# Two-layer dense-adjacency graph network with layer norms, 5120 nodes

A Trainium2 kernel in raw Bass, and a series of changes to it. Each change is traced through the code, then its result is given.

The first layer walks the adjacency in 20 column blocks of 10 units: the sync engine loads units into ten `nat` slots, the scalar engine copies a rounded high part into `ring`, and GpSimd subtracts to get the low part. The tensor engine accumulates each block in `sum_t`, `turn_t` and `t_split` turn and split that sum into `th`, and `turn_unit` transposes every unit so that `keep_high` and `keep_low` can store its two parts in `kept`. One block later `sum_h` multiplies `th` with `kept`: units 0, 2, 4 and 6 accumulate in PSUM banks 0 to 3, and the other six pass through bank `ACC` into `hT` by `add_h`. Before and during block 0 a software pipeline over five groups computes `h0` and the operand `eg`; after the last block come the other layer norms and the second-layer product over row groups. Every engine has its own instruction stream, and only the named semaphores order one engine against another.

## The inputs

The reference program's inputs, by name, type and shape:

~~~text
x: float32 [5120, 64]
adj: float32 [5120, 5120]
L0_gnn_W_u: float32 [64, 64]
L0_gnn_diag_u: float32 [2048]
L0_gnn_par_u: float32 [2]
L0_gnn_W_i: float32 [64, 64]
L0_gnn_diag_i: float32 [3072]
L0_gnn_par_i: float32 [2]
L0_gnn_ln_gamma: float32 [64]
L0_gnn_ln_beta: float32 [64]
L1_gnn_W: float32 [64, 128]
~~~

## The kernel

This version passes the check below.

~~~python
from contextlib import ExitStack
import concourse.bass as bass
from concourse import mybir
F32 = mybir.dt.float32
F32R = mybir.dt.float32r
BF16 = mybir.dt.bfloat16
ALU = mybir.AluOpType
ACT = mybir.ActivationFunctionType
AX = mybir.AxisListType
P = 128
N = 5120
D = 64
EPS = 1e-5
NT = N // P
BANK = 512
W = 256
CB = W // P
NB = N // W
Y = BANK // P
NU = NT // Y
SLOTS = 10
G = BANK // D
NG = NT // G
UT = 2048 // P
WUI = 0
WBD = WUI + 4 * D
DIAG = WBD + 4 * D
PAR = DIAG + NT
GAM = PAR + 4
BET = GAM + D
SMALL = BET + D
IN_PSUM = [0, 2, 4, 6]
IN_SBUF = [g for g in range(NU) if g not in IN_PSUM]
NS = len(IN_SBUF)
RES = NB - 1
BU = NB - 1
assert NU % SLOTS == 0 and NB % SLOTS == 0 and NU % 2 == 0 and BU % 2 == 1
def build(nc, x, units, units_T, small, out):
    with ExitStack() as ctx:
        def sb(name, shape, dt=F32):
            return ctx.enter_context(nc.sbuf_tensor(name, shape, dt))
        def sem(name):
            return ctx.enter_context(nc.semaphore(name))
        kept = sb("kept", [P, 2, CB, N], F32R)
        nat = sb("nat", [P, SLOTS, Y * W])
        ring = sb("ring", [P, 4, 2, BANK], F32R)
        eg = sb("eg", [P, NT, 2, D], F32R)
        hT = sb("hT", [P, N])
        xr = sb("xr", [P, NT, D])
        tT = sb("tT", [P, W])
        th = sb("th", [P, CB, 2, D], F32R)
        yT = sb("yT", [P, BANK])
        ident = sb("ident", [P, P])
        twoid = sb("twoid", [P, D])
        zeros = sb("zeros", [P, BANK], BF16)
        degp = sb("degp", [P, NT, NB])
        rdeg = sb("rdeg", [P, 3, NT])
        coef = sb("coef", [P, NT])
        parp = sb("parp", [P, 2])
        sm = sb("sm", [P, SMALL])
        eps = sb("eps", [P, 1])
        first = sb("first", [P, 1])
        fb = sb("fb", [P, 2, G, D])
        fT = sb("fT", [P, G // 2, P])
        st = sb("st", [P, 4, G, 6])
        mv = sb("mv", [P, 4, G, 2])
        sd = sb("sd", [P, 4, G])
        rs = sb("rs", [P, 4, G])
        nm = sb("nm", [P, 2, G])
        wui = sm[:, WUI:WBD].rearrange("p (w h d) -> p w h d", w=2, h=2)
        wbd = sm[:, WBD:DIAG].rearrange("p (h m) -> p h m", h=2)
        par = sm[:, PAR:GAM].rearrange("p (w n) -> p w n", w=2)
        gam, bet = sm[:, GAM:BET], sm[:, BET:SMALL]
        h0 = hT[:, 0:NT * D].rearrange("p (k d) -> p k d", d=D)
        hn = hT[:].rearrange("p (c q) -> p c q", c=NG)[:, :, 0:G * D]
        hn = hn.rearrange("p c (y d) -> p c y d", d=D)
        ps = ctx.enter_context(nc.psum_tensor("ps", [P, 8 * BANK], F32))
        ACC, TB, TR = 4, 5, 6
        YG, HB, FB = 2, 5, 7
        BACC, BFIN = 0, 6
        def bank(b, n=BANK):
            return ps[:, b * BANK:b * BANK + n]
        def tiles(b, n=G):
            return bank(b, n * D).rearrange("p (y d) -> p y d", d=D)
        yg = ps[:, YG * BANK:(YG + 2) * BANK].rearrange("p (y m d) -> p y m d", m=2, d=D)
        x_landed = [sem(f"x_landed{g}") for g in range(NG)]
        small_landed = sem("small_landed")
        landed = [sem(f"landed{s}") for s in range(SLOTS)]
        stored = sem("stored")
        consts = sem("consts")
        vec = sem("vec")
        pool_own = sem("pool_own")
        h0_var = sem("h0_var")
        h0_sd = sem("h0_sd")
        h0_ready = sem("h0_ready")
        h0_T = sem("h0_T")
        h0T_ready = sem("h0T_ready")
        hw_done = sem("hw_done")
        ef_ready = sem("ef_ready")
        eh_ready = sem("eh_ready")
        e_ready = sem("e_ready")
        xrb_ready = sem("xrb_ready")
        nat_h = sem("nat_h")
        nat_l = sem("nat_l")
        t_summed = sem("t_summed")
        t_copied = sem("t_copied")
        t_turned = sem("t_turned")
        t_high = sem("t_high")
        t_ready = sem("t_ready")
        h_summed = sem("h_summed")
        h_added = sem("h_added")
        h_copied = sem("h_copied")
        piece_T = sem("piece_T")
        piece_h = [sem(f"piece_h{c}") for c in range(CB)]
        piece_l = sem("piece_l")
        h_turned = sem("h_turned")
        hn_var = sem("hn_var")
        hn_sd = sem("hn_sd")
        h_centred = sem("h_centred")
        x2_ready = sem("x2_ready")
        x2_var = sem("x2_var")
        x2_sd = sem("x2_sd")
        x2_rs = sem("x2_rs")
        f_ready = sem("f_ready")
        f_T = sem("f_T")
        fT_ready = sem("fT_ready")
        y_done = sem("y_done")
        gh_ready = sem("gh_ready")
        g_ready = sem("g_ready")
        b_h = sem("b_h")
        b_l = [sem(f"b_l{c}") for c in range(CB)]
        b_used = sem("b_used")
        y_summed = sem("y_summed")
        y_copied = sem("y_copied")
        y_turned = sem("y_turned")
        y_scaled = sem("y_scaled")
        final = sem("final")
        block = ctx.enter_context(nc.Block())
        def landed_a(i, g):
            return (i * (NU // SLOTS) + g // SLOTS + 1) * 16
        def landed_b(r, u):
            per = NB // SLOTS - (u % SLOTS == SLOTS - 1)
            return (NB * NU // SLOTS + r * per + u // SLOTS + 1) * 16
        def rows_of(dram, n):
            return dram[n * P:(n + 1) * P, :] if isinstance(n, int) else dram[bass.ds(n * P, P), :]
        def parts(u, c):
            return ring[:, u % 2 * CB + c]
        def b_units(s):
            us = [u for u in range((s - 2) * 4, (s - 1) * 4) if 0 <= u < BU]
            return [us[n:n + 1] for n in range(4)]
        def h_units(s):
            return range(Y + 4 * s, min(Y + 4 * s + 4, NU))
        def row_groups(engine, steps):
            with engine.Fori(0, (NU - 2) // 2) as m:
                steps(2 * m + 1, 1)
                steps(2 * m + 2, 0)
            steps(NU - 1, 1)
        @block.sync
        def _(sp):
            def load_x(g):
                sp.dma_start(xr[:, g * G:(g + 1) * G, :], x[:, g * G:(g + 1) * G, :]).then_inc(x_landed[g], 16)
            def load_a(i, g):
                if not (isinstance(i, int) and i == 0 and g < SLOTS):
                    sp.wait_ge(piece_T, (i * NU + g - SLOTS + 1) * CB)
                sp.dma_start(nat[:, g % SLOTS], rows_of(units, i * NU + g)).then_inc(landed[g % SLOTS], 16)
            def load_b(r, u):
                if isinstance(r, int) and r == 0 and u < SLOTS:
                    sp.wait_ge(piece_T, (NB * NU + u - SLOTS + 1) * CB)
                else:
                    back = SLOTS if u >= SLOTS else BU if u == SLOTS - 1 else BU - SLOTS
                    for c in range(CB):
                        sp.wait_ge(b_l[c], r * BU + u - back + 1)
                sp.dma_start(nat[:, u % SLOTS], rows_of(units_T, r * BU + u)).then_inc(landed[u % SLOTS], 16)
            load_x(0)
            sp.dma_start(sm[:], small).then_inc(small_landed, 16)
            load_a(0, 0)
            load_x(1)
            load_a(0, 1)
            load_x(2)
            load_a(0, 2)
            load_x(3)
            load_a(0, 3)
            load_x(4)
            for g in range(4, NU):
                load_a(0, g)
            with sp.Fori(1, NB) as i:
                for g in range(NU):
                    load_a(i, g)
            for u in range(BU):
                load_b(0, u)
            with sp.Fori(1, NU) as r:
                for u in range(BU):
                    load_b(r, u)
        @block.gpsimd
        def _(pool):
            nc.gpsimd.memset(ident[:], 0.0).then_inc(pool_own, 1)
            nc.gpsimd.memset(twoid[:], 0.0).then_inc(pool_own, 1)
            nc.gpsimd.memset(zeros[:], 0.0).then_inc(consts, 1)
            nc.gpsimd.memset(eps[:], EPS).then_inc(consts, 1)
            pool.wait_ge(pool_own, 2)
            nc.gpsimd.affine_select(out=ident[:], in_=ident[:], compare_op=ALU.not_equal, fill=1.0, base=0,
                                    pattern=[[-1, P]], channel_multiplier=1).then_inc(consts, 1)
            nc.gpsimd.affine_select(out=twoid[:], in_=twoid[:], compare_op=ALU.not_equal, fill=1.0, base=0,
                                    pattern=[[-1, D]], channel_multiplier=1).then_inc(pool_own, 1)
            pool.wait_ge(pool_own, 3)
            nc.gpsimd.affine_select(out=twoid[:], in_=twoid[:], compare_op=ALU.not_equal, fill=1.0, base=-D,
                                    pattern=[[-1, D]], channel_multiplier=1).then_inc(consts, 1)
            own = 3
            def low(i, g):
                for p in range(2):
                    pool.wait_ge(nat_h, (i * NU + g) * 2 + p + 1)
                    a = (2 * g + p) % 4
                    nc.gpsimd.tensor_tensor(ring[:, a, 1, :],
                                            nat[:, g % SLOTS, p * BANK:(p + 1) * BANK],
                                            ring[:, a, 0, :].bitcast(F32),
                                            ALU.subtract).then_inc(nat_l, 1)
            low(0, 0)
            low(0, 1)
            for n in range(2, 2 * NU):
                low(n // NU, n % NU)
            with pool.Fori(2, NB) as i:
                for g in range(NU):
                    low(i, g)
            pool.wait_ge(xrb_ready, NG)
            pool.wait_ge(small_landed, 16)
            def b_low(u):
                pool.wait_ge(b_h, u * CB + 2)
                nc.gpsimd.tensor_tensor(parts(u, 1)[:, 1, :], nat[:, u % SLOTS, BANK:2 * BANK],
                                        parts(u, 1)[:, 0, :].bitcast(F32), ALU.subtract).then_inc(b_l[1], 1)
            for s in range(NG + 2):
                first, *others = b_units(s)
                for u in first:
                    b_low(u)
                if s < NG:
                    ks = slice(s * G, s * G + G)
                    pool.wait_ge(h_centred, s + 1)
                    nc.gpsimd.tensor_tensor(hn[:, s], hn[:, s], rs[:, s % 2, :].unsqueeze(2).to_broadcast([P, G, D]),
                                            ALU.mult).then_inc(pool_own, 1)
                    pool.wait_ge(pool_own, own + 1)
                    nc.gpsimd.tensor_tensor(hn[:, s], hn[:, s], gam.unsqueeze(1).to_broadcast([P, G, D]),
                                            ALU.mult).then_inc(pool_own, 1)
                    own += 2
                    pool.wait_ge(pool_own, own)
                    nc.gpsimd.tensor_tensor(xr[:, ks, :], xr[:, ks, :], hn[:, s], ALU.add).then_inc(x2_ready, 1)
                for us in others:
                    for u in us:
                        b_low(u)
        @block.tensor
        def _(pe):
            pe.wait_ge(consts, 4)
            pe.wait_ge(small_landed, 16)
            def h0_turn(g):
                pe.wait_ge(h0_ready, g + 1)
                if g >= 1:
                    pe.wait_ge(h0T_ready, g)
                for y in range(G // 2):
                    mm = nc.tensor.transpose(bank(2)[:, y * P:(y + 1) * P], h0[:, g * G + 2 * y:g * G + 2 * y + 2, :],
                                             ident[:])
                mm.then_inc(h0_T, 1)
            def h0_w(g):
                pe.wait_ge(h0T_ready, g + 1)
                if g >= 1:
                    pe.wait_ge(ef_ready, g)
                who = 0 if g * G < UT else 1
                for y in range(G):
                    mm = nc.tensor.matmul(bank(3)[:, y * D:(y + 1) * D], fT[:, y // 2, :], wui[:, who, y % 2, :],
                                          start=True, stop=True)
                mm.then_inc(hw_done, 1)
            def sum_t(i, g):
                n = i * NU + g
                if g == 0 and not (isinstance(i, int) and i == 0):
                    pe.wait_ge(t_copied, i)
                for y in range(Y):
                    if y % 2 == 0:
                        pe.wait_ge(nat_l, n * 2 + y // 2 + 1)
                    a = (2 * g + y // 2) % 4
                    for s in range(2):
                        mm = nc.tensor.matmul(bank(TB, W), eg[:, g * Y + y, :, :], ring[:, a, s, (y % 2) * W:(y % 2 + 1) * W],
                                              start=(g == 0 and y == 0 and s == 0),
                                              stop=(g == NU - 1 and y == Y - 1 and s == 1), skip_group_check=True)
                mm.then_inc(t_summed, 1)
            def turn_t(i):
                pe.wait_ge(t_copied, i + 1)
                if not (isinstance(i, int) and i == 0):
                    pe.wait_ge(h_added, i * NS)
                for c in range(CB):
                    mm = nc.tensor.matmul(bank(ACC)[:, c * D:(c + 1) * D], tT[:, c * P:(c + 1) * P], twoid[:],
                                          start=True, stop=True)
                mm.then_inc(t_turned, 1)
            def sum_h(i, g):
                n = i * NU + g
                pe.wait_ge(piece_l, (n + 1) * CB)
                if g == 0:
                    pe.wait_ge(t_ready, i + 1)
                if g in IN_PSUM:
                    to = bank(IN_PSUM.index(g))
                else:
                    to = bank(ACC)
                    if IN_SBUF.index(g) > 0:
                        pe.wait_ge(h_added, i * NS + IN_SBUF.index(g))
                for c in range(CB):
                    for s in range(2):
                        mm = nc.tensor.matmul(to, th[:, c, :, :], kept[:, s, c, g * BANK:(g + 1) * BANK],
                                              start=(g in IN_SBUF and c == 0 and s == 0),
                                              stop=(g in IN_SBUF and c == CB - 1 and s == 1), skip_group_check=True)
                mm.then_inc(h_summed, 1)
            def turn_unit(i, g):
                n = i * NU + g
                for c in range(CB):
                    if not (isinstance(i, int) and n == 0):
                        pe.wait_ge(piece_l, (n - 1) * CB + c + 1)
                    for y in range(Y):
                        mm = nc.tensor.transpose(bank(TR + c)[:, y * P:(y + 1) * P],
                                                 nat[:, g % SLOTS, y * W + c * P:y * W + (c + 1) * P], ident[:])
                    mm.then_inc(piece_T, 1)
            def block_steps(i):
                for g in range(NU):
                    sum_t(i, g)
                    sum_h(i - 1, g)
                    turn_unit(i, g)
                turn_t(i)
            for g in range(2):
                h0_turn(g)
                h0_w(g)
            for k in range(NG):
                pe.wait_ge(e_ready, k + 1)
                sum_t(0, 2 * k)
                if k + 2 < NG:
                    h0_turn(k + 2)
                turn_unit(0, 2 * k)
                if k + 2 < NG:
                    h0_w(k + 2)
                sum_t(0, 2 * k + 1)
                turn_unit(0, 2 * k + 1)
            turn_t(0)
            pe.wait_ge(ef_ready, NG)
            for b in range(len(IN_PSUM)):
                nc.tensor.matmul(bank(b), zeros[:, 0:P], zeros[:], start=True, stop=False, skip_group_check=True)
            with pe.Fori(1, NB) as i:
                block_steps(i)
            def turn_h(c):
                units = range((c + 1) * G // Y)
                pe.wait_ge(h_copied, len([g for g in units if g in IN_PSUM]))
                pe.wait_ge(h_added, (NB - 1) * NS + len([g for g in units if g in IN_SBUF]))
                if c >= 2:
                    pe.wait_ge(h_centred, c - 1)
                elif c == 1:
                    pe.wait_ge(piece_l, NB * NU * CB)
                for y in range(G):
                    k = c * G + y
                    mm = nc.tensor.matmul(bank(HB + c % 2)[:, y * D:(y + 1) * D], hT[:, k * P:(k + 1) * P], twoid[:],
                                          start=True, stop=True)
                mm.then_inc(h_turned, 1)
            def f_turn(c):
                pe.wait_ge(f_ready, c + 1)
                if c >= 1:
                    pe.wait_ge(fT_ready, c)
                for y in range(G // 2):
                    mm = nc.tensor.transpose(bank(FB)[:, y * P:(y + 1) * P], fb[:, c % 2, 2 * y:2 * y + 2, :], ident[:])
                mm.then_inc(f_T, 1)
            def f_w(c):
                pe.wait_ge(fT_ready, c + 1)
                if c >= 1:
                    pe.wait_ge(g_ready, c)
                else:
                    pe.wait_ge(h_copied, len(IN_PSUM))
                for y in range(G):
                    mm = nc.tensor.matmul(ps[:, YG * BANK + y * P:YG * BANK + (y + 1) * P], fT[:, y // 2, :],
                                          wbd[:, y % 2, :], start=True, stop=True)
                mm.then_inc(y_done, 1)
            def b_sum(r, u, odd=0):
                for c in range(CB):
                    pe.wait_ge(b_l[c], r * BU + u + 1)
                    for s in range(2):
                        mm = nc.tensor.matmul(bank(BACC + odd), eg[:, u * CB + c, :, :], parts(u + odd, c)[:, s, :],
                                              start=(u == 0 and c == 0 and s == 0), stop=False,
                                              skip_group_check=True)
                    mm.then_inc(b_used, 1)
            def b_kept(r, odd=0):
                for c in range(CB):
                    for s in range(2):
                        rows = slice(r * BANK, (r + 1) * BANK) if isinstance(r, int) else bass.ds(r * BANK, BANK)
                        mm = nc.tensor.matmul(bank(BACC + odd), eg[:, RES * CB + c, :, :], kept[:, s, c, rows],
                                              start=False, stop=(c == CB - 1 and s == 1), skip_group_check=True)
                mm.then_inc(y_summed, 1)
            def b_finish(r):
                pe.wait_ge(y_copied, r + 1)
                if not (isinstance(r, int) and r == 0):
                    pe.wait_ge(y_scaled, r)
                for y in range(Y):
                    mm = nc.tensor.matmul(bank(BFIN)[:, y * D:(y + 1) * D], yT[:, y * P:(y + 1) * P], twoid[:],
                                          start=True, stop=True)
                mm.then_inc(y_turned, 1)
            for g in range(Y):
                sum_h(NB - 1, g)
            turn_h(0)
            turn_h(1)
            for s in range(NG + 2):
                b = b_units(s)
                if b[0]:
                    pe.wait_ge(g_ready, s - 1)
                for u in b[0]:
                    b_sum(0, u)
                for g in h_units(s):
                    sum_h(NB - 1, g)
                if 0 <= s - 1 < NG:
                    f_turn(s - 1)
                if s + 2 < NG:
                    turn_h(s + 2)
                if 0 <= s - 1 < NG:
                    f_w(s - 1)
                for u in b[1] + b[2] + b[3]:
                    b_sum(0, u)
            b_kept(0)
            def group_steps(r, odd):
                for u in range(BU):
                    b_sum(r, u, odd)
                    if u == 3:
                        b_finish(r - 1)
                b_kept(r, odd)
            row_groups(pe, group_steps)
            b_finish(NU - 1)
        @block.scalar
        def _(act):
            act.wait_ge(consts, 4)
            def h0_std(g):
                act.wait_ge(h0_var, g + 1)
                nc.scalar.activation(sd[:, g % 2, :], mv[:, g % 2, :, 1], ACT.Sqrt, bias=eps[:]).then_inc(h0_sd, 1)
            def h0T_copy(g):
                act.wait_ge(h0_T, g + 1)
                if g >= 1:
                    act.wait_ge(hw_done, g)
                nc.scalar.copy(fT[:], bank(2).rearrange("p (y r) -> p y r", r=P)).then_inc(h0T_ready, 1)
            def e_high(g):
                act.wait_ge(ef_ready, g + 1)
                nc.scalar.copy(eg[:, g * G:(g + 1) * G, 0, :], fb[:, g % 2, :, :]).then_inc(eh_ready, 1)
            def high(i, g):
                act.wait_ge(landed[g % SLOTS], landed_a(i, g))
                if not (isinstance(i, int) and i == 0 and g < 2):
                    act.wait_ge(t_summed, i * NU + g - 1)
                for y in range(Y):
                    a = (2 * g + y // 2) % 4
                    ins = nc.scalar.activation(ring[:, a, 0, (y % 2) * W:(y % 2 + 1) * W], nat[:, g % SLOTS, y * W:(y + 1) * W],
                                               ACT.Copy, accum_out=degp[:, g * Y + y, bass.ds(i, 1)])
                    if y % 2 == 1:
                        ins.then_inc(nat_h, 1)
            def keep_high(i, g):
                for c in range(0 if isinstance(i, int) and i == 0 else 1, CB):
                    act.wait_ge(piece_T, (i * NU + g) * CB + c + 1)
                    nc.scalar.copy(kept[:, 0, c, g * BANK:(g + 1) * BANK], bank(TR + c)).then_inc(piece_h[c], 1)
            def copy_t(i):
                act.wait_ge(t_summed, (i + 1) * NU)
                if not (isinstance(i, int) and i == 0):
                    act.wait_ge(t_turned, i)
                nc.scalar.copy(tT[:], bank(TB, W)).then_inc(t_copied, 1)
            def t_split(i):
                act.wait_ge(t_turned, i + 1)
                nc.scalar.copy(th[:, :, 0, :], tiles(ACC, CB)).then_inc(t_high, 1)
            def block_steps(i, more=True):
                for g in range(NU):
                    if g < NU - 2:
                        high(i, g + 2)
                    elif more:
                        high(i + 1, g + 2 - NU)
                    if g == NU - 1:
                        copy_t(i)
                    keep_high(i, g)
                t_split(i)
            nc.scalar.activation(first[:], eps[:], ACT.Sqrt)
            h0_std(0)
            h0_std(1)
            h0T_copy(0)
            high(0, 0)
            h0_std(2)
            high(0, 1)
            h0T_copy(1)
            e_high(0)
            h0_std(3)
            e_high(1)
            for k in range(NG):
                if k + 2 < NG:
                    h0T_copy(k + 2)
                for g in (2 * k, 2 * k + 1):
                    high(*((0, g + 2) if g < NU - 2 else (1, g + 2 - NU)))
                    if g == NU - 1:
                        copy_t(0)
                    keep_high(0, g)
                if k + 2 < NG:
                    e_high(k + 2)
                if k + 4 < NG:
                    h0_std(k + 4)
            t_split(0)
            with act.Fori(1, NB - 1) as i:
                block_steps(i)
            block_steps(NB - 1, more=False)
            def copy_h(g):
                act.wait_ge(h_summed, (NB - 1) * NU + g + 1)
                nc.scalar.copy(hT[:, g * BANK:(g + 1) * BANK], bank(IN_PSUM.index(g))).then_inc(h_copied, 1)
            def std(c, which, have, give):
                act.wait_ge(have, c + 1)
                nc.scalar.activation(sd[:, which, :], mv[:, which, :, 1], ACT.Sqrt, bias=eps[:]).then_inc(give, 1)
            def b_high(r, u, odd=0):
                act.wait_ge(landed[u % SLOTS], landed_b(r, u))
                if isinstance(r, int) and r == 0 and u < 2:
                    act.wait_ge(t_summed, NB * NU)
                for c in range(CB):
                    if not (isinstance(r, int) and r == 0 and u < 2):
                        act.wait_ge(b_used, (r * BU + u - 2) * CB + c + 1)
                    nc.scalar.copy(parts(u + odd, c)[:, 0, :], nat[:, u % SLOTS, c * BANK:(c + 1) * BANK]
                                   ).then_inc(b_h, 1)
            def make_f(c):
                act.wait_ge(x2_rs, c + 1)
                if c >= 2:
                    act.wait_ge(f_T, c - 1)
                for y in range(G):
                    a = nc.scalar.activation(fb[:, c % 2, y, :], xr[:, c * G + y, :], ACT.Relu,
                                             bias=nm[:, c % 2, y:y + 1], scale=rs[:, 2 + c % 2, y:y + 1])
                a.then_inc(f_ready, 1)
            for g in range(Y):
                if g in IN_PSUM:
                    copy_h(g)
            std(0, 0, hn_var, hn_sd)
            for s in range(NG + 2):
                b = b_units(s)
                for u in b[0]:
                    b_high(0, u)
                if 0 <= s - 1 < NG:
                    make_f(s - 1)
                for g in h_units(s):
                    if g in IN_PSUM:
                        copy_h(g)
                for u in b[1]:
                    b_high(0, u)
                if s + 1 < NG:
                    std(s + 1, (s + 1) % 2, hn_var, hn_sd)
                if 0 <= s - 1 < NG:
                    act.wait_ge(f_T, s)
                    if s > 1:
                        act.wait_ge(y_done, s - 1)
                    nc.scalar.copy(fT[:], bank(FB).rearrange("p (y r) -> p y r", r=P)).then_inc(fT_ready, 1)
                for u in b[2]:
                    b_high(0, u)
                if s < NG:
                    std(s, 2 + s % 2, x2_var, x2_sd)
                if 0 <= s - 1 < NG:
                    act.wait_ge(y_done, s)
                    nc.scalar.copy(eg[:, (s - 1) * G:s * G, 0, :], yg[:, :, 1, :]).then_inc(gh_ready, 1)
                for u in b[3]:
                    b_high(0, u)
            def copy_y(r, odd):
                act.wait_ge(y_summed, r + 1)
                if not (isinstance(r, int) and r == 0):
                    act.wait_ge(y_turned, r)
                nc.scalar.copy(yT[:], bank(BACC + odd)).then_inc(y_copied, 1)
            def store(r):
                act.wait_ge(final, r + 1)
                ks = slice(r * Y, (r + 1) * Y) if isinstance(r, int) else bass.ds(r * Y, Y)
                act.dma_start(out[:, ks, :], xr[:, ks, :]).then_inc(stored, 16)
            def group_steps(r, odd):
                for u in range(BU):
                    b_high(r, u, odd)
                    if u == 1:
                        copy_y(r - 1, 1 - odd)
                    if u == 12:
                        store(r - 1)
            row_groups(act, group_steps)
            copy_y(NU - 1, 1)
            store(NU - 1)
            act.wait_ge(stored, 16 * NU)
        @block.vector
        def _(dve):
            own = [0]
            def link(ins):
                own[0] += 1
                ins.then_inc(vec, 1)
                dve.wait_ge(vec, own[0])
            def moments(src, which, give):
                for y in range(G):
                    ins = nc.vector.bn_stats(st[:, which, y, :], src[:, y, :])
                link(ins)
                for y in range(G):
                    ins = nc.vector.bn_aggr(mv[:, which, y, :], st[:, which, y, :])
                ins.then_inc(give, 1)
            def reciprocal(which, have, c):
                dve.wait_ge(have, c + 1)
                link(nc.vector.reciprocal(rs[:, which, :], sd[:, which, :]))
            def h0_moments(g):
                dve.wait_ge(x_landed[g], 16)
                moments(xr[:, g * G:(g + 1) * G, :], g % 2, h0_var)
            def h0_normal(g):
                ks = slice(g * G, (g + 1) * G)
                mean, inv = (a.unsqueeze(2).to_broadcast([P, G, D]) for a in (mv[:, g % 2, :, 0], rs[:, g % 2, :]))
                reciprocal(g % 2, h0_sd, g)
                link(nc.vector.tensor_tensor(h0[:, ks, :], xr[:, ks, :], mean, ALU.subtract))
                nc.vector.scalar_tensor_tensor(out=h0[:, ks, :], in0=h0[:, ks, :], scalar=0.0, in1=inv,
                                               op0=ALU.max, op1=ALU.mult).then_inc(h0_ready, 1)
            def make_e(g):
                ks = slice(g * G, (g + 1) * G)
                dve.wait_ge(hw_done, g + 1)
                dve.wait_ge(h0_ready, g + 1)
                e = fb[:, g % 2, :, :]
                link(nc.vector.tensor_tensor(e, tiles(3), coef[:, ks].unsqueeze(2).to_broadcast([P, G, D]), ALU.mult))
                nc.vector.tensor_tensor(e, e, h0[:, ks, :], ALU.add).then_inc(ef_ready, 1)
            def e_low(g):
                ks = slice(g * G, (g + 1) * G)
                dve.wait_ge(ef_ready, g + 1)
                dve.wait_ge(eh_ready, g + 1)
                nc.vector.tensor_tensor(eg[:, ks, 1, :], fb[:, g % 2, :, :], eg[:, ks, 0, :].bitcast(F32), ALU.subtract
                                        ).then_inc(e_ready, 1)
            def residual(g):
                v = xr[:, g * G:(g + 1) * G, :]
                link(nc.vector.tensor_tensor(v, v, h0[:, g * G:(g + 1) * G, :], ALU.add))
                nc.vector.tensor_tensor(v, v, bet.unsqueeze(1).to_broadcast([P, G, D]), ALU.add).then_inc(xrb_ready, 1)
            def keep_low(i, g):
                to = slice(g * BANK, (g + 1) * BANK)
                for c in range(CB):
                    if c == 0 and not (isinstance(i, int) and i == 0):
                        dve.wait_ge(piece_T, (i * NU + g) * CB + 1)
                        nc.vector.tensor_copy(kept[:, 0, 0, to], bank(TR)).then_inc(piece_h[0], 1)
                    dve.wait_ge(piece_h[c], i * NU + g + 1)
                    nc.vector.tensor_tensor(kept[:, 1, c, to], bank(TR + c), kept[:, 0, c, to].bitcast(F32),
                                            ALU.subtract).then_inc(piece_l, 1)
            def add_h(i, g):
                if g not in IN_SBUF:
                    return
                dve.wait_ge(h_summed, i * NU + g + 1)
                to = hT[:, g * BANK:(g + 1) * BANK]
                if isinstance(i, int) and i == 0:
                    nc.vector.tensor_copy(to, bank(ACC)).then_inc(h_added, 1)
                else:
                    nc.vector.tensor_tensor(to, bank(ACC), to, ALU.add).then_inc(h_added, 1)
            def t_split(i):
                dve.wait_ge(t_high, i + 1)
                nc.vector.tensor_tensor(th[:, :, 1, :], tiles(ACC, CB), th[:, :, 0, :].bitcast(F32), ALU.subtract
                                        ).then_inc(t_ready, 1)
            def block_steps(i):
                for g in range(NU):
                    add_h(i - 1, g)
                    keep_low(i, g)
                t_split(i)
            h0_moments(0)
            h0_normal(0)
            h0_moments(1)
            dve.wait_ge(small_landed, 16)
            link(nc.vector.tensor_tensor(parp[:], par[:, :, 0], par[:, :, 1], ALU.mult))
            nc.vector.tensor_scalar(coef[:, 0:UT], sm[:, DIAG:DIAG + UT], parp[:, 0:1], None, ALU.mult)
            link(nc.vector.tensor_scalar(coef[:, UT:NT], sm[:, DIAG + UT:DIAG + NT], parp[:, 1:2], None, ALU.mult))
            h0_normal(1)
            h0_moments(2)
            make_e(0)
            e_low(0)
            h0_normal(2)
            make_e(1)
            h0_moments(3)
            e_low(1)
            for k in range(NG):
                keep_low(0, 2 * k)
                if k + 3 < NG:
                    h0_normal(k + 3)
                if k + 2 < NG:
                    make_e(k + 2)
                keep_low(0, 2 * k + 1)
                if k + 2 < NG:
                    e_low(k + 2)
                if k + 4 < NG:
                    h0_moments(k + 4)
                for g in ([], [], [0], [1, 2], [3, 4])[k]:
                    residual(g)
            t_split(0)
            dve.wait_ge(xrb_ready, NG)
            block_steps(1)
            with dve.Fori(2, NB) as i:
                block_steps(i)
            def b_low(r, u, odd=0):
                for c in range(1 if isinstance(r, int) and r == 0 else CB):
                    dve.wait_ge(b_h, (r * BU + u) * CB + c + 1)
                    nc.vector.tensor_tensor(parts(u + odd, c)[:, 1, :], nat[:, u % SLOTS, c * BANK:(c + 1) * BANK],
                                            parts(u + odd, c)[:, 0, :].bitcast(F32), ALU.subtract).then_inc(b_l[c], 1)
            def x2_factors(c):
                reciprocal(2 + c % 2, x2_sd, c)
                if c >= 2:
                    dve.wait_ge(f_ready, c - 1)
                nc.vector.scalar_tensor_tensor(out=nm[:, c % 2, :], in0=mv[:, 2 + c % 2, :, 0], scalar=-1.0,
                                               in1=rs[:, 2 + c % 2, :], op0=ALU.mult, op1=ALU.mult).then_inc(x2_rs, 1)
            dve.wait_ge(nat_h, NB * NU * 2)
            link(nc.vector.tensor_reduce(rdeg[:, 0, :], degp[:], AX.X, ALU.add))
            link(nc.vector.tensor_scalar(rdeg[:, 1, :], rdeg[:, 0, :], 1.0, None, ALU.add))
            link(nc.vector.reciprocal(rdeg[:, 2, :], rdeg[:, 1, :]))
            for g in range(Y):
                add_h(NB - 1, g)
            def h_moments(c):
                dve.wait_ge(h_turned, c + 1)
                moments(tiles(HB + c % 2), c % 2, hn_var)
            h_moments(0)
            for s in range(NG + 2):
                b = b_units(s)
                if s < NG:
                    reciprocal(s % 2, hn_sd, s)
                    nc.vector.tensor_tensor(hn[:, s], tiles(HB + s % 2),
                                            mv[:, s % 2, :, 0].unsqueeze(2).to_broadcast([P, G, D]),
                                            ALU.subtract).then_inc(h_centred, 1)
                for u in b[0]:
                    b_low(0, u)
                for g in h_units(s):
                    add_h(NB - 1, g)
                if s + 1 < NG:
                    h_moments(s + 1)
                for u in b[1]:
                    b_low(0, u)
                if s < NG:
                    dve.wait_ge(x2_ready, s + 1)
                    moments(xr[:, s * G:(s + 1) * G, :], 2 + s % 2, x2_var)
                for u in b[2]:
                    b_low(0, u)
                if s < NG:
                    x2_factors(s)
                if 0 <= s - 1 < NG:
                    dve.wait_ge(gh_ready, s)
                    ks = slice((s - 1) * G, s * G)
                    nc.vector.tensor_tensor(eg[:, ks, 1, :], yg[:, :, 1, :], eg[:, ks, 0, :].bitcast(F32), ALU.subtract)
                    nc.vector.tensor_tensor(xr[:, ks, :], yg[:, :, 0, :], xr[:, ks, :], ALU.add).then_inc(g_ready, 1)
                for u in b[3]:
                    b_low(0, u)
            dve.wait_ge(b_l[1], BU)
            def finish(r):
                dve.wait_ge(y_turned, r + 1)
                ks = slice(r * Y, (r + 1) * Y) if isinstance(r, int) else bass.ds(r * Y, Y)
                if not (isinstance(r, int) and r == 0):
                    dve.wait_ge(final, r)
                v = fb[:, 0, 0:Y, :]
                nc.vector.tensor_tensor(v, tiles(BFIN, Y), rdeg[:, 2, ks].unsqueeze(2).to_broadcast([P, Y, D]),
                                        ALU.mult).then_inc(y_scaled, 1)
                dve.wait_ge(y_scaled, r + 1)
                nc.vector.tensor_tensor(xr[:, ks, :], v, xr[:, ks, :], ALU.add).then_inc(final, 1)
            def group_steps(r, odd):
                for u in range(BU):
                    b_low(r, u, odd)
                    if u == 8:
                        finish(r - 1)
            row_groups(dve, group_steps)
            finish(NU - 1)
def laid_out(x, adj, L0_gnn_W_u, L0_gnn_diag_u, L0_gnn_par_u, L0_gnn_W_i, L0_gnn_diag_i, L0_gnn_par_i,
             L0_gnn_ln_gamma, L0_gnn_ln_beta, L1_gnn_W):
    import numpy as np
    adj = np.asarray(adj)
    small = np.zeros((P, SMALL), np.asarray(x).dtype)
    for n, w in enumerate((L0_gnn_W_u, L0_gnn_W_i)):
        small[0:D, WUI + 2 * n * D:WUI + (2 * n + 1) * D] = w
        small[D:P, WUI + (2 * n + 1) * D:WUI + (2 * n + 2) * D] = w
    for m in range(2):
        wt = np.asarray(L1_gnn_W)[:, m * D:(m + 1) * D].T
        small[0:D, WBD + m * D:WBD + (m + 1) * D] = wt
        small[D:P, WBD + (2 + m) * D:WBD + (3 + m) * D] = wt
    small[:, DIAG:PAR] = np.concatenate([L0_gnn_diag_u, L0_gnn_diag_i]).reshape(NT, P).T
    small[:, PAR:PAR + 2] = L0_gnn_par_u
    small[:, PAR + 2:GAM] = L0_gnn_par_i
    small[:, GAM:BET] = L0_gnn_ln_gamma
    small[:, BET:SMALL] = L0_gnn_ln_beta
    return {
        "x": np.ascontiguousarray(np.asarray(x).reshape(NT, P, D).transpose(1, 0, 2)),
        "units": np.ascontiguousarray(adj.reshape(NU, Y, P, NB, W).transpose(3, 0, 2, 1, 4)).reshape(NB * NU * P, Y * W),
        "units_T": np.ascontiguousarray(
            adj.reshape(NU, BANK, NB, CB, P)[:, :, :BU].transpose(0, 2, 4, 3, 1)).reshape(NU * BU * P, CB * BANK),
        "small": small,
    }
def kernel(**inputs):
    import numpy as _np
    import concourse.bacc as _bacc
    from concourse import mybir as _mybir
    from concourse.bass_utils import run_bass_kernel_spmd as _run
    nc = _bacc.Bacc("TRN2", target_bir_lowering=False, num_devices=1)
    arrays, args = {}, []
    for name, a in laid_out(**inputs).items():
        arrays[f"in_{name}"] = a
        args.append(nc.dram_tensor(f"in_{name}", a.shape, _mybir.dt.from_np(a.dtype), kind="ExternalInput").ap())
    args.append(nc.dram_tensor("out", (P, NT, D), _mybir.dt.float32, kind="ExternalOutput").ap())
    build(nc, *args)
    r = _run(nc, [arrays], core_ids=[0])
    out = _np.asarray(r.results[0]["out"])
    return _np.ascontiguousarray(out.transpose(1, 0, 2)).reshape(N, D)
~~~

## The check

Each version is built for the chip and then run in the instruction-level simulator with its race detector on. The run must end, and the outputs must be finite and agree with the reference within bounds. A version can fail by a data race (a PSUM bank conflict among them), a semaphore race, a deadlock, NaN or inf, wrong values, a read of memory that it has not written, or a refusal by the build. The simulator fills memory that was never written with NaN and refuses most reads of bytes that still belong to an earlier tile.

## Change 1, to the kernel above

~~~diff
--- before.py
+++ after.py
@@ -99,6 +99,7 @@
         ef_ready = sem("ef_ready")
         eh_ready = sem("eh_ready")
         e_ready = sem("e_ready")
+        xh_ready = sem("xh_ready")
         xrb_ready = sem("xrb_ready")
         nat_h = sem("nat_h")
         nat_l = sem("nat_l")
@@ -214,15 +215,22 @@
                                             nat[:, g % SLOTS, p * BANK:(p + 1) * BANK],
                                             ring[:, a, 0, :].bitcast(F32),
                                             ALU.subtract).then_inc(nat_l, 1)
+            pool.wait_ge(small_landed, 16)
             low(0, 0)
             low(0, 1)
-            for n in range(2, 2 * NU):
-                low(n // NU, n % NU)
+            for g in range(NG):
+                ks = slice(g * G, g * G + G)
+                for n in (2 * g + 2, 2 * g + 3):
+                    low(n // NU, n % NU)
+                pool.wait_ge(xh_ready, g + 1)
+                nc.gpsimd.tensor_tensor(xr[:, ks, :], xr[:, ks, :], bet.unsqueeze(1).to_broadcast([P, G, D]),
+                                        ALU.add).then_inc(xrb_ready, 1)
+            for g in range(2, NU):
+                low(1, g)
             with pool.Fori(2, NB) as i:
                 for g in range(NU):
                     low(i, g)
             pool.wait_ge(xrb_ready, NG)
-            pool.wait_ge(small_landed, 16)
             def b_low(u):
                 pool.wait_ge(b_h, u * CB + 2)
                 nc.gpsimd.tensor_tensor(parts(u, 1)[:, 1, :], nat[:, u % SLOTS, BANK:2 * BANK],
@@ -485,10 +493,10 @@
                     if g == NU - 1:
                         copy_t(0)
                     keep_high(0, g)
-                if k + 2 < NG:
-                    e_high(k + 2)
-                if k + 4 < NG:
-                    h0_std(k + 4)
+                    if g % 2 == 0 and k + 4 < NG:
+                        h0_std(k + 4)
+                    if g % 2 == 1 and k + 2 < NG:
+                        e_high(k + 2)
             t_split(0)
             with act.Fori(1, NB - 1) as i:
                 block_steps(i)
@@ -639,8 +647,8 @@
                     keep_low(i, g)
                 t_split(i)
             h0_moments(0)
+            h0_moments(1)
             h0_normal(0)
-            h0_moments(1)
             dve.wait_ge(small_landed, 16)
             link(nc.vector.tensor_tensor(parp[:], par[:, :, 0], par[:, :, 1], ALU.mult))
             nc.vector.tensor_scalar(coef[:, 0:UT], sm[:, DIAG:DIAG + UT], parp[:, 0:1], None, ALU.mult)
@@ -654,18 +662,18 @@
             h0_moments(3)
             e_low(1)
             for k in range(NG):
-                keep_low(0, 2 * k)
                 if k + 3 < NG:
                     h0_normal(k + 3)
+                if k + 4 < NG:
+                    h0_moments(k + 4)
+                keep_low(0, 2 * k)
                 if k + 2 < NG:
                     make_e(k + 2)
                 keep_low(0, 2 * k + 1)
                 if k + 2 < NG:
                     e_low(k + 2)
-                if k + 4 < NG:
-                    h0_moments(k + 4)
-                for g in ([], [], [0], [1, 2], [3, 4])[k]:
-                    residual(g)
+                ks = slice(k * G, (k + 1) * G)
+                nc.vector.tensor_tensor(xr[:, ks, :], xr[:, ks, :], h0[:, ks, :], ALU.add).then_inc(xh_ready, 1)
             t_split(0)
             dve.wait_ge(xrb_ready, NG)
             block_steps(1)
~~~

The beta add moves from the vector engine to GpSimd behind the new `xh_ready`, the first-layer moments run earlier on the vector engine, and `h0_std` and `e_high` change places on the scalar engine. Two things are to be checked: whether every `h0_var` that `h0_std(k + 4)` awaits comes without needing a later `e_high`, and whether GpSimd's `xh_ready` waits between `low` calls close no cycle.

With `NG` = 5 the test `k + 4 < NG` holds only at `k` = 0, so the one such call is `h0_std(4)`, which waits for `h0_var` at 5. Each `h0_moments` adds one. Groups 0 to 3 are counted before the vector loop, and `h0_moments(4)` stands in trip 0 behind `h0_normal(3)` and ahead of `keep_low(0, 0)`. The code up to it needs `h0_sd` at 4 and, in `e_low(1)`, `eh_ready` at 2. The scalar engine issues `h0_std(3)` and `e_high(1)` before its loop, so no later `e_high` is needed.

GpSimd waits for `xh_ready` at g + 1 after issuing `low` through the second unit past 2g + 1, which brings `nat_l` to 4g + 8. The vector engine raises `xh_ready` at the end of trip g, after `keep_low(0, 2 * k + 1)` and any `e_low`. Unit 2g + 1 reaches `turn_unit` once `nat_l` is 4g + 4, so no `low` behind the wait is needed. `bet` is covered by GpSimd's leading `small_landed` wait, and `xrb_ready` still receives five increments.

Verdict: it passes the check.

Result: the version passed the check.

## Change 2, to the kernel above

This one passes the check and is taken as given; a later change starts from it.

~~~diff
--- before.py
+++ after.py
@@ -316,8 +316,12 @@
             def block_steps(i):
                 for g in range(NU):
                     sum_t(i, g)
-                    sum_h(i - 1, g)
-                    turn_unit(i, g)
+                    if g == 0:
+                        turn_unit(i, g)
+                        sum_h(i - 1, g)
+                    else:
+                        sum_h(i - 1, g)
+                        turn_unit(i, g)
                 turn_t(i)
             for g in range(2):
                 h0_turn(g)
@@ -445,6 +449,8 @@
                     if y % 2 == 1:
                         ins.then_inc(nat_h, 1)
             def keep_high(i, g):
+                if g == 0 and not (isinstance(i, int) and i == 0):
+                    act.wait_ge(h_summed, (i - 1) * NU + 1)
                 for c in range(0 if isinstance(i, int) and i == 0 else 1, CB):
                     act.wait_ge(piece_T, (i * NU + g) * CB + c + 1)
                     nc.scalar.copy(kept[:, 0, c, g * BANK:(g + 1) * BANK], bank(TR + c)).then_inc(piece_h[c], 1)
@@ -458,12 +464,12 @@
                 nc.scalar.copy(th[:, :, 0, :], tiles(ACC, CB)).then_inc(t_high, 1)
             def block_steps(i, more=True):
                 for g in range(NU):
+                    if g == NU - 1:
+                        copy_t(i)
                     if g < NU - 2:
                         high(i, g + 2)
                     elif more:
                         high(i + 1, g + 2 - NU)
-                    if g == NU - 1:
-                        copy_t(i)
                     keep_high(i, g)
                 t_split(i)
             nc.scalar.activation(first[:], eps[:], ACT.Sqrt)
@@ -475,20 +481,20 @@
             high(0, 1)
             h0T_copy(1)
             e_high(0)
+            e_high(1)
             h0_std(3)
-            e_high(1)
             for k in range(NG):
                 if k + 2 < NG:
                     h0T_copy(k + 2)
                 for g in (2 * k, 2 * k + 1):
-                    high(*((0, g + 2) if g < NU - 2 else (1, g + 2 - NU)))
                     if g == NU - 1:
                         copy_t(0)
+                    high(*((0, g + 2) if g < NU - 2 else (1, g + 2 - NU)))
                     keep_high(0, g)
+                    if g % 2 == 0 and 1 <= k < NG - 3:
+                        h0_std(k + 3)
                 if k + 2 < NG:
                     e_high(k + 2)
-                if k + 4 < NG:
-                    h0_std(k + 4)
             t_split(0)
             with act.Fori(1, NB - 1) as i:
                 block_steps(i)
@@ -613,6 +619,8 @@
                 nc.vector.tensor_tensor(v, v, bet.unsqueeze(1).to_broadcast([P, G, D]), ALU.add).then_inc(xrb_ready, 1)
             def keep_low(i, g):
                 to = slice(g * BANK, (g + 1) * BANK)
+                if g == 0 and not (isinstance(i, int) and i == 0):
+                    dve.wait_ge(h_summed, (i - 1) * NU + 1)
                 for c in range(CB):
                     if c == 0 and not (isinstance(i, int) and i == 0):
                         dve.wait_ge(piece_T, (i * NU + g) * CB + 1)
~~~

## Change 3, to the kernel above

~~~diff
--- before.py
+++ after.py
@@ -222,7 +222,6 @@
                 for g in range(NU):
                     low(i, g)
             pool.wait_ge(xrb_ready, NG)
-            pool.wait_ge(small_landed, 16)
             def b_low(u):
                 pool.wait_ge(b_h, u * CB + 2)
                 nc.gpsimd.tensor_tensor(parts(u, 1)[:, 1, :], nat[:, u % SLOTS, BANK:2 * BANK],
~~~

The change deletes GpSimd's own wait on `small_landed`, which stood after its wait on `xrb_ready` and before the second-layer work. Two things are to be checked: whether `xrb_ready` reaching `NG` implies that the load of `sm` has landed before GpSimd reads `gam`, and whether no GpSimd instruction ahead of that wait reads `sm`.

`xrb_ready` is raised only by the last instruction of `residual(g)` on the vector engine, which adds `bet`, a slice of `sm`. The lists `([], [], [0], [1, 2], [3, 4])` call it for groups 0 to 4, five increments against the wait for `NG` = 5. The vector engine runs `dve.wait_ge(small_landed, 16)` before `parp`, well ahead of its loop. The load of `sm` is one transfer with an increment of 16, and the full 16 means that all of it has landed. `xrb_ready` at 5 therefore follows the landing, and GpSimd's read of `gam`, behind that wait, follows it too.

Ahead of the wait GpSimd issues memsets of `ident`, `twoid`, `zeros` and `eps`, three `affine_select` calls on `ident` and `twoid`, and the `low` calls. `low` reads `nat` and the high part in `ring` and writes the low part in `ring`. None of these names `sm`, `gam` or `bet`. The `b_low` helper that follows reads `nat` and `ring` as well. The deleted line ordered nothing that the chain through `xrb_ready` does not already order.

Verdict: it passes the check.

Result: the version passed the check.

## Change 4, on top of change 2

~~~diff
--- before.py
+++ after.py
@@ -449,8 +449,6 @@
                     if y % 2 == 1:
                         ins.then_inc(nat_h, 1)
             def keep_high(i, g):
-                if g == 0 and not (isinstance(i, int) and i == 0):
-                    act.wait_ge(h_summed, (i - 1) * NU + 1)
                 for c in range(0 if isinstance(i, int) and i == 0 else 1, CB):
                     act.wait_ge(piece_T, (i * NU + g) * CB + c + 1)
                     nc.scalar.copy(kept[:, 0, c, g * BANK:(g + 1) * BANK], bank(TR + c)).then_inc(piece_h[c], 1)
~~~

The change deletes the scalar engine's wait on `h_summed` at unit 0 in `keep_high`, leaving the one in the vector engine's `keep_low`. Two things are to be checked: whether `piece_T` or another remaining wait orders the scalar copy into `kept[:, 0, 1]` after `sum_h(i - 1, 0)` reads it, and whether the wait in `keep_low` covers all the vector engine's writes to unit 0 of `kept`.

In block 1 `keep_high(1, 0)` copies `bank(TR + c)` into `kept[:, 0, 1]`, columns 0 to 511, after waiting for `piece_T` at 22. The tensor engine raises `piece_T` to 22 in `turn_unit(1, 0)`, which this version issues ahead of `sum_h(0, 0)`. The scalar wait before that, in `high(1, 2)`, is for `t_summed` at 11, raised by `sum_t(1, 0)`, which is earlier still. `sum_h(0, 0)` reads the same columns of `kept[:, 0, 1]` in its `c` = 1, `s` = 0 matmul. No remaining scalar wait ahead of the copy follows that read, and the waits of `sum_h`, `piece_l` at 2 and `t_ready` at 1, concern only work of block 0.

On the vector engine the wait for `h_summed` at 1 stands ahead of the `for c` loop in `keep_low`. Its writes to `kept[:, 0, 0]`, `kept[:, 1, 0]` and `kept[:, 1, 1]` all come behind it, so they are covered.

The scalar copy is left free to overwrite block 0's high part while `sum_h(0, 0)` still has to multiply it, so `kept` has a data race between the two engines.

Verdict: it fails with a data race.

Result: the version failed with a data race.

~~~text
RaceCondition: Single-core race (core 0)
READ(kept) without proper synchronization with prior op WRITE(kept) which is Activation instruction #91, but this READ is only synchronized with Activation instructions through #86.
Prior Instruction I-2528 : ACT TensorCopy wait:S[piece_T]>=R[Activation_tmp_2525] out=[dt.float32r@kept_set+5120:[[20480, 128], [1, 512]]] in=[dt.float32@ps_set+3584:[[4096, 128], [1, 512]]]  update:S[piece_h1]++1
Current Instruction I-1135 :  PE Matmult out=[dt.float32@ps_set:[[4096, 128], [1, 512]]] in=[dt.float32r@kept_set+5120:[[20480, 128], [1, 512]], dt.float32r@th_set+128:[[256, 128], [1, 128]]] start_tensor_calc=False stop_tensor_calc=False tile_size=(128, 128) tile_position=(0, 0) 
~~~
